# A change to a kernel

A Trainium2 kernel in Tile. Each change is traced through the code before it is run; then its result is given, and at the end why.

## The kernel

This version passes the check below. Parts that the changes do not touch are left out, as marked.

~~~python
from contextlib import ExitStack
import concourse.bass as bass
import concourse.tile as tile
from concourse import mybir
from concourse.bass import ds, ts
from concourse.masks import make_identity
from concourse._compat import with_exitstack
F32 = mybir.dt.float32
I32 = mybir.dt.int32
AF = mybir.ActivationFunctionType
ALU = mybir.AluOpType
AX = mybir.AxisListType
P = 128
# ... lines 14 to 27 left out
):
    nc = tc.nc
    B, C, T = x.shape
# ... lines 31 to 49 left out
    def matmul(*args, **kw):
        tc.keep_in_program_order(nc.tensor.matmul(*args, **kw))
    def transpose(*args):
        tc.keep_in_program_order(nc.tensor.transpose(*args))
# ... lines 54 to 60 left out
    dram = ctx.enter_context(tc.tile_pool(name="dram", bufs=1, space=bass.MemoryType.DRAM))
    products = {n: dram.tile([C, C], F32, name=f"product_{n}") for n in "mz"}
    weights = {"q": w[0], "k": w[1], "v": w[2], "p": w[3], **products}
    class GroupNorm:
        def __init__(self, layer, uid, pinned=False):
# ... lines 66 to 68 left out
        def half_stats(self, c, half, xh):
            if self.st[c] is None:
                self.st[c] = small.tile([P, 2, 6], F32, tag="bnst", bufs=8, name=f"bnst_{self.uid}_{c}")
            stats = nc.vector.bn_stats(self.st[c][:, half, :], xh)
            if self.pinned:
                tc.keep_in_program_order(stats)
        def end_stats(self, c):
            nc.vector.bn_aggr(self.mv[:, c, :], self.st[c])
        def stats(self, c, xt):
            for i in range(2):
                self.half_stats(c, i, xt[:, ts(i, HT)])
# ... lines 80 to 103 left out
        def apply(self, engine, dst, src, c):
            s, b = self.s[:, c : c + 1], self.b[:, c : c + 1]
            if engine is nc.scalar:
                tc.keep_in_program_order(nc.scalar.activation(dst, src, AF.Identity, bias=b, scale=s))
            else:
                engine.tensor_scalar(dst, src, s, b, ALU.mult, ALU.add)
    def left_sums(lo, hi, s124, add, sub):
        n = len(lo)
        s1, s2, s4 = ([f(j) for j in range(n)] for f in s124)
        a11, a21, a12, a22 = [l[0] for l in lo], [l[1] for l in lo], [h[0] for h in hi], [h[1] for h in hi]
        steps = [lambda j=j: add(s1[j], a21[j], a22[j]) for j in range(n)]
        steps += [lambda j=j: sub(s2[j], s1[j], a11[j]) for j in range(n)]
        steps += [lambda j=j: sub(a21[j], a11[j], a21[j]) for j in range(n)]
        steps += [lambda j=j: sub(s4[j], a12[j], s2[j]) for j in range(n)]
        return {1: a11, 2: a12, 3: s4, 4: a22, 5: s1, 6: s2, 7: a21}, steps
    def right_sums(lo, hi, t124, sub):
# ... lines 120 to 122 left out
        steps = [lambda j=j: sub(t1[j], b12[j], b11[j]) for j in range(n)]
        steps += [lambda j=j: sub(t2[j], b22[j], t1[j]) for j in range(n)]
        steps += [lambda j=j: sub(b12[j], b22[j], b12[j]) for j in range(n)]
        steps += [lambda j=j: sub(t4[j], b21[j], t2[j]) for j in range(n)]
        return {1: b11, 2: b21, 3: b22, 4: t4, 5: t1, 6: t2, 7: b12}, steps
    def main_path(ctx):
        big = ctx.enter_context(tc.tile_pool(name="big", bufs=NBIG))
        wpool = ctx.enter_context(tc.tile_pool(name="wpool", bufs=3))
# ... lines 131 to 135 left out
        def big_tile(name, shape=(P, T)):
            return big.tile(list(shape), F32, tag="big", name=name)
        def pair_tile(name):
            return big_tile(name, (P, 2, HT))
# ... lines 140 to 143 left out
        def psum_pools(stage, bufs):
            finish()
            ps_stack.close()
            ps_pools[:] = [
                ps_stack.enter_context(
                    tc.tile_pool(name=f"ps_{stage}_{n}", bufs=bufs, space=bass.MemoryType.PSUM)
                ) for n in "abc"
            ]
        def load_x(b, c, what):
            t = big_tile(f"{what}_{b}_{c}")
            nc.sync.dma_start(t, x[b, c * P : (c + 1) * P, :])
            return t
        background = []
        def run_background(n):
            for _ in range(min(n, len(background))):
                background.pop(0)()
# ... lines 160 to 163 left out
        def wino(uid, mm, done, middle=(6, 2, 5, 7), hooks=(), after=(), back=2):
            hooks = list(hooks)
# ... lines 166 to 172 left out
            def step(p):
# ... lines 174 to 193 left out
                run_background(back)
                for f in hooks.pop(0) if hooks else ():
                    f()
            step(1)
            finish()
            for p in middle:
                step(p)
            tail.extend([lambda: step(4), lambda: step(3), *after])
        wdram = {n: dram.tile([P, 7, 2, C // 2], F32, name=f"sums_{n}") for n in weights}
        def weight_factors(t):
            return {p: t[:, ORDER.index(p), :, :] for p in range(1, 8)}
        def prepare(n):
            t = wpool.tile([P, 7, 2, C // 2], F32, tag="w", name=f"prepare_{n}")
            half = lambda kh, mh: weights[n][ts(kh, C // 2), ts(mh, C // 2)].rearrange("(k p) m -> p k m", p=P)
            f = weight_factors(t)
            for p, kh, mh in ((1, 0, 0), (7, 0, 1), (4, 1, 1), (2, 1, 0)):
                nc.sync.dma_start(f[p], half(kh, mh))
            _, steps = left_sums(
                [(f[1], f[7])], [(f[2], f[4])], (lambda j: f[5], lambda j: f[6], lambda j: f[3]),
                lambda *a: tc.keep_in_program_order(nc.vector.tensor_add(*a)),
                lambda *a: tc.keep_in_program_order(nc.vector.tensor_sub(*a)),
            )
# ... lines 216 to 222 stand in the diff
            a11, a21, a12, a22 = quarter(0, 0), quarter(0, 1), quarter(1, 0), quarter(1, 1)
            s1, s2, s3, s4 = (u[:, i, :, :] for i in range(4))
            for dst, x, y, op in (
                (s1, a21, a22, ALU.add), (s2, s1, a11, ALU.subtract), (s3, a11, a21, ALU.subtract),
                (s4, a12, s2, ALU.subtract),
            ):
                tc.keep_in_program_order(nc.gpsimd.tensor_tensor(dst, x, y, op))
# ... lines 230 to 238 stand in the diff
            if uses:
                n = uses.pop(0)
                t = wpool.tile([P, 7 * C], F32, tag="w", name=f"w_{n[0]}_{len(uses)}")
                if isinstance(n, tuple):
                    t = t.rearrange("p (i j m) -> p i j m", i=4, j=7)
                    i = n[1]
                    t = t[:, : 4 - i]
                    nc.sync.dma_start(t, wdram2[n[0]][:, 4 * i : 4 + 3 * i])
                else:
                    t = t.rearrange("p (i k m) -> p i k m", i=7, k=2)
                    nc.sync.dma_start(t, wdram[n])
                loaded.append((n, t))
        def weight_part(n):
            name, t = loaded.pop(0)
            assert name == n
            return t
        def weight(n):
            return weight_factors(weight_part(n))
        def image_factors(h, uid, sub=nc.vector.tensor_sub):
            tiles = [pair_tile(f"t{i}_{uid}") for i in (1, 2, 4)]
            halves = lambda t: (t[:, :HT], t[:, HT:])
            return right_sums(
                [halves(t) for t in h[:2]], [halves(t) for t in h[2:]],
                [lambda j, t=t: t[:, j, :] for t in tiles], sub,
            )
        def by_channel(wf, hf, uid, done, **kw):
            def mm(p, i, ps, start):
                for k in range(2):
                    matmul(ps, wf[p][:, k, ts(i, P)], hf[p][k], start=start and k == 0, stop=k == 1, skip_group_check=True)
            wino(uid, mm, done, **kw)
        def by_token(wf, hf, name, **kw):
            out = [big_tile(f"{name}_{j}", (P, 2, C)) for j in range(NS // 2)]
            def mm(p, i, ps, start):
                for jj in range(2):
                    for k in range(2):
                        matmul(
                            ps[:, ts(jj, C // 2)], hf[p][k][:, ts(2 * i + jj, P)], wf[p][:, k, :],
                            start=start and (jj, k) == (0, 0), stop=(jj, k) == (1, 1), skip_group_check=True,
                        )
            def done(i, r, c, ps, u):
                dst = out[2 * c + i][:, :, ts(r, C // 2)]
                src = ps.rearrange("p (a b) -> p a b", a=2)
                if u is None:
                    nc.scalar.copy(dst, src)
                else:
                    nc.vector.tensor_add(dst, src, u.rearrange("p (a b) -> p a b", a=2))
            wino(name, mm, done, **kw)
            return out
        def biased(out, bias):
            def done(i, r, c, ps, u):
                oc = 2 * r + i
                dst = out[oc][:, ts(c, HT)]
                if u is None:
                    nc.scalar.activation(dst, ps, AF.Identity, bias=bias[:, oc : oc + 1])
                else:
                    nc.vector.scalar_tensor_tensor(dst, ps, bias[:, oc : oc + 1], u, ALU.add, ALU.add)
            return done
        def channel_tiles(name):
            return [big_tile(f"{name}_{c}") for c in range(KC)]
        def conv(wf, hf, bias, name, **kw):
            out = channel_tiles(name)
            by_channel(wf, hf, name, biased(out, bias), **kw)
            return out
        def inner_factors(hf, uid, pin=lambda ins: ins):
            f, steps = {}, []
            for p in ORDER:
                t = big_tile(f"inner{p}_{uid}", (P, 4, 2 * P))
                t1, t2, t3, t4 = (t[:, i, :] for i in range(4))
                b11, b12, b21, b22 = (hf[p][k][:, ts(i, 2 * P)] for k in range(2) for i in range(2))
                f[p] = {1: b11, 2: b21, 3: b22, 4: t4, 5: t1, 6: t2, 7: t3}
                def make(ops=((t1, b12, b11), (t2, b22, t1), (t3, b22, b12), (t4, b21, t2))):
                    for dst, x, y in ops:
                        pin(nc.gpsimd.tensor_tensor(dst, x, y, ALU.subtract))
                steps.append(make)
            return f, steps
        def query_factors(f, uid):
            t = big_tile(f"inner_{uid}", (P, 4, 2 * P))
            s1, s2, s3, s4 = (t[:, i, :] for i in range(4))
            a11, a21, a12, a22 = (f[k][:, ts(i, 2 * P)] for k in range(2) for i in range(2))
            for dst, x, y, op in (
                (s1, a21, a22, ALU.add), (s2, s1, a11, ALU.subtract), (s3, a11, a21, ALU.subtract),
                (s4, a12, s2, ALU.subtract),
            ):
                tc.keep_in_program_order(nc.gpsimd.tensor_tensor(dst, x, y, op))
            return {1: a11, 2: a12, 3: s4, 4: a22, 5: s1, 6: s2, 7: s3}
        def inner_steps(uid, parity, k, mm, add, y, x, extra, after7, final, early=()):
# ... lines 325 to 354 left out
                    extra(1, 1, True, False)
                elif j == 7:
                    mm(ps["b"], 7, False)
                    add(y(1, 1), ps["b"], [tmp["c5"]])
                    extra(1, 1, False, True)
                elif j == 3:
                    mm(ps["c"], 3, False)
                    add(y(0, 1), ps["c"], [tmp["u2"]])
                    extra(0, 1, False, True)
                elif j == 4:
                    mm(ps["b"], 4, False)
                    put(y(1, 0), "b", (1, 0))
                    extra(1, 0, True, True)
                run_background(1)
            step(1)
            finish()
            for g in early:
                g()
            for j in (6, 2, 5, 7):
                step(j)
            for g in after7:
# ... lines 376 to 382 stand in the diff
                if len(places) == 2 and places[0][0] == places[1][0] and places[0][1] < places[1][1]:
                    t = out[2 * places[0][0] + r].rearrange("p (c q n) -> p c q n", c=2, q=2)
                    return [t[:, :, cc, :]]
                return [
                    out[2 * i + r].rearrange("p (c q n) -> p c q n", c=2, q=2)[:, c : c + 1, cc, :] for i, c in places
                ]
            def add(dst, ps, x):
                n = max(len(dst), len(x))
                for i in range(n):
                    d = dst[i] if len(dst) == n else dst[0][:, i : i + 1, :]
                    psi = ps[:, i : i + 1, :] if n > 1 else ps
                    xi = x[i] if len(x) == n else x[0][:, i : i + 1, :]
                    if isinstance(d, tuple):
                        d, oc = d
                        nc.vector.scalar_tensor_tensor(d, psi, bias[:, oc : oc + 1], xi, ALU.add, ALU.add)
                    else:
                        nc.vector.tensor_add(d, psi, xi)
            def more(dst, x, y, r, cc):
                (d,), (x,), (y,) = (blocks([at], r, cc) for at in (dst, x, y))
                nc.gpsimd.tensor_tensor(d, x, y, ALU.add)
            def biased_half(i, c):
                if bias is not None:
                    for r in range(2):
                        oc = 2 * i + r
                        t = out[oc][:, ts(c, HT)]
                        tc.keep_in_program_order(nc.scalar.activation(t, t, AF.Identity, bias=bias[:, oc : oc + 1]))
            def pair(s, products, y, x, final):
                def written(r, cc):
                    to = blocks(y, r, cc)
                    if s < 3 or bias is None:
                        return to
                    return [(t, 2 * i + r) for t, (i, _) in zip(to, y)]
# ... lines 415 to 421 stand in the diff
                            more((0, 1), (0, 1), (1, 1), r, cc)
                        if done:
                            more((1, 1), (1, 0), (1, 1), r, cc)
                inner_steps(
                    f"{name}_{s}", s % 2, len(products), mm, add, written, x and (lambda *at: blocks(x, *at)),
                    extra, hooks.pop(0) if hooks else (), final,
                )
            weights2 = [weight_part((n, 0))]
            pair(0, (1, 5), [(1, 0), (1, 1)], None, [])
            pair(1, (2, 6), [(0, 0), (0, 1)], [(1, 0), (1, 0)], [load_weight, lambda: biased_half(0, 0)])
            weights2.append(weight_part((n, 1)))
            pair(2, (7,), [(1, 0)], [(0, 1)], [lambda: biased_half(1, 1)])
            pair(3, (3, 4), [(0, 1), (1, 0)], [(0, 1), (1, 0)], [load_weight, *after])
            return out
        def reciprocals(total, uid, across, queue=nc.sync):
            sums = acc_tile(f"sums_{uid}")[:, : 2 * P].rearrange("p (a b) -> p a b", a=2)
            for i in range(4):
                matmul(sums[ts(i, 32), :, :], ones[:, :32], total[:, :, ts(i, P)], start=True, stop=True)
            rc = rpool.tile([P, 2, P], F32, tag="rc", name=f"rc_{uid}")
            nc.vector.reciprocal(rc, sums)
            nc.vector.tensor_tensor(low_recs, low_recs, rc, ALU.min)
# ... lines 443 to 450 left out
            else:
                r = rpool.tile([P, HT], F32, tag="r", name=f"r_{uid}")
                for j in range(2):
                    row = rows[j : j + 1].rearrange("j i n -> j (i n)")
                    queue.dma_start(r[ts(j, 64), :], row.to_broadcast([64, HT]))
            return r
        def attention0(b, q, k, v, a, extra):
            n = 0
            for hp in range(KC):
                for tb in (0, 1) if hp < KC - 1 else (1, 0):
                    uid = f"0_{b}_{hp}_{tb}"
                    total = pair_tile(f"sum_{uid}")
                    es = []
                    for s in range(NS):
                        sc = ps_pools[(0, 2, 1)[n % 3]].tile([P, 2, HT], F32, tag="sc", name=f"sc_{uid}_{s}")
                        n += 1
                        for j in range(2):
                            matmul(
                                sc[:, j, :], k[hp][ts(j, 64), ts(s, P)], q[hp][ts(j, 64), ts(tb, HT)],
                                start=True, stop=True,
                            )
                        e = pair_tile(f"e_{uid}_{s}")
                        nc.scalar.activation(e, sc, AF.Exp, scale=(C // 8) ** -0.5)
                        if s == 1:
                            nc.vector.tensor_add(total, es[0], e)
                        elif s > 1:
                            nc.vector.tensor_add(total, total, e)
                        es.append(e)
                    for f in extra.pop(0) if extra else ():
                        f()
                    av = acc_tile(f"av_{uid}")
# ... lines 482 to 488 stand in the diff
                        f()
                    dst = a[hp][:, ts(tb, HT)]
                    nc.scalar.copy(dst, av)
                    last = (hp, tb) == (KC - 1, 0)
                    r = reciprocals(total, uid, False, nc.scalar if last else nc.sync)
                    if not last:
                        nc.gpsimd.tensor_tensor(dst, dst, r, ALU.mult)
                    else:
                        scaled = lambda dst=dst, r=r: tc.keep_in_program_order(nc.vector.tensor_mul(dst, dst, r))
            assert not extra
            return scaled
        def scores1(f, gf, gsteps, first, uid, stats):
            scale = C**-0.5
            e = {(c, cc, r): pair_tile(f"e_{uid}_{c}{cc}{r}") for r in range(2) for c in range(2) for cc in range(2)}
            total = pair_tile(f"sum_{uid}")
            parts = [pair_tile(f"sum{r}_{uid}") for r in range(2)]
            g2 = {1: first}
            def factors(p):
                g2[p] = query_factors(gf[p], f"{p}_{uid}")
            def blocks(at, r, cc):
                return [e[at[1], cc, at[0]][:, :, ts(r, 2 * P)]]
            def add(dst, ps, x):
                nc.vector.tensor_add(dst[0], ps, x[0])
            def more(dst, x, y, r, cc):
                tc.keep_in_program_order(
# ... lines 514 to 518 left out
            def add_up(r, c):
                on = lambda dst, x, y: lambda: tc.keep_in_program_order(nc.gpsimd.tensor_tensor(dst, x, y, ALU.add))
# ... lines 521 to 526 left out
            def product(s, p, y, x, before, small, after7=(), final=()):
                def mm(ps, j, start):
                    for i in range(2):
                        matmul(
                            ps[:, i, :], f[p][j][:, ts(i, P)], g2[p][j], start=start and i == 0, stop=True, skip_group_check=True
# ... lines 532 to 537 left out
                inner_steps(
                    f"{uid}_{s}", s % 2, 2, mm, add, lambda *at: blocks(y, *at), x and (lambda *at: blocks(x, *at)),
                    extra, after7, final, [lambda: background.extend(small), *(lambda q=q: factors(q) for q in before)],
                )
            product(0, 1, (1, 0), None, [2], stats[:3] + gsteps[:2])
            product(1, 2, (0, 0), (1, 0), [5], gsteps[2:4], (), [lambda: exps(0, 0)])
            product(2, 5, (1, 1), None, [6, 4], gsteps[4:] + stats[3:5])
            product(3, 6, (1, 0), (1, 0), [7, 3], [])
            product(4, 7, (1, 0), (1, 0), [], stats[5:7])
            product(5, 3, (0, 1), (0, 1), [], stats[7:10] + add_up(0, 0), [lambda: exps(1, 1)], [lambda: exps(0, 1)])
            product(
                6, 4, (1, 0), (1, 0), [], stats[10:] + add_up(1, 1) + add_up(0, 1), (),
                [lambda: exps(1, 0), lambda: background.extend(add_up(1, 0) + steps)],
# ... lines 551 to 553 left out
            fs, steps = right_sums(
# ... lines 555 to 558 left out
            return total, {p: [x[:, i, :] for x in fs[p] for i in range(2)] for p in fs}
        def values1(b, zf, ef, r, xt, uid, hooks):
            def mm(p, i, ps, start):
                for k in range(4):
                    matmul(
                        ps, zf[p][k // 2][:, k % 2, ts(i, P)], ef[p][k], start=start and k == 0, stop=k == 3, skip_group_check=True
                    )
            def done(i, row, c, ps, u):
# ... lines 567 to 573 left out
                xh = xt[oc][:, ts(c, HT)]
                nc.vector.scalar_tensor_tensor(xh, o, obias[1][:, oc : oc + 1], xh, ALU.add, ALU.add)
                nc.sync.dma_start(out[b, oc * P : (oc + 1) * P, ts(c, HT)], xh)
            wino(f"av_{uid}", mm, done, middle=(2, 5, 6, 7), hooks=hooks, back=4)
        def raw(n, i):
            ts_ = [pair_tile(f"raw{n}_{h}") for h in range(2)]
            for kc in range(KC):
                nc.sync.dma_start(ts_[kc // 2][:, kc % 2, :], w[i, ts(kc, P), :])
# ... lines 582 to 587 left out
        def natural(wt, nm, banks):
# ... lines 589 to 591 left out
            for kc in range(KC):
                for o in range(KC):
                    transpose(pt[o][:, ts(kc, P)], wt[kc][:, ts(o, P)], ident)
            spread(lambda o, copy: tc.keep_in_program_order(copy(t[o], pt[o])), KC)
            return t
        def product(lhs, rhs, nm, hooks=()):
            hooks = dict(hooks)
            ts_ = [pair_tile(f"prod{nm}_{h}") for h in range(2)]
            for ic in range(KC):
                ps = ps_tile("a", f"ps_w{nm}_{ic}")
                for kc in range(KC):
                    matmul(ps, lhs[kc][:, ts(ic, P)], rhs[kc], start=(kc == 0), stop=(kc == KC - 1))
                    if ic * KC + kc in hooks:
                        hooks[ic * KC + kc]()
                nc.scalar.copy(ts_[ic // 2][:, ic % 2, :], ps)
                if ic % 2:
                    nc.sync.dma_start(
                        products[nm][ts(ic // 2, C // 2), :].rearrange("(kc p) o -> p kc o", p=P), ts_[ic // 2]
                    )
        def bias_products(lhs):
            n = len(lhs)
            ps = acc_tile("ps_bias")
            for kc in range(KC):
                for i, (m, vec) in enumerate(lhs):
                    matmul(ps[32 * i : 32 * i + 1, :], pcol(vec, kc), m[kc], start=(kc == 0), stop=(kc == KC - 1))
            row = big_tile("bias_rows")
            rows = dram.tile([n, C], F32, name="bias_rows_dram")
# ... lines 619 to 625 left out
        def prologue():
            raw_k = raw("k", 5)
            raw_q = raw("q", 4)
            h0 = [load_x(0, c, "h0") for c in range(KC)]
            first = {n: prepare(n) for n in "vqk"}
            wk = natural(raw_k, "k", ("a", "b"))
            wq = natural(raw_q, "q", ("c", "acc"))
            norm = GroupNorm(0, "0_0", pinned=True)
            for c in range(KC):
                norm.stats(c, h0[c])
            hf, steps = image_factors(h0, "h0_0")
            def normed():
                norm.affine(acc_tile("gvar_0_0")[:, :KC])
                for c in range(KC):
                    norm.apply(nc.scalar if c % 2 else nc.gpsimd, h0[c], h0[c], c)
            product(
                wq, wk, "m", {6: lambda: norm.group_mean(acc_tile("gmean_0_0")[:, :KC]), 9: normed},
            )
            raw_v = raw("v", 6)
            raw_p = raw("p", 7)
            for f in first["v"][1]:
                f()
            background.extend(steps)
            for n in "qk":
                background.extend(first[n][1])
# ... lines 651 to 657 stand in the diff
            q = conv(weight_factors(first["q"][0]), hf, pcols("bq0"), "q0_0")
            keep2("q", first["q"][0])
            keep2("k", first["k"][0])
            t, steps = prepare("m")
            k = conv(weight_factors(first["k"][0]), hf, pcols("bk0"), "k0_0", hooks=[[], [], [], [], steps])
            finish()
            keep2("m", t)
            raw_p0 = raw("p0", 3)
            wv = natural(raw_v, "v", "bc")
            norm1.group_mean(acc_tile("gmean_0_1")[:, :KC])
            product(wv, raw_p, "z")
            norm1.affine(acc_tile("gvar_0_1")[:, :KC])
            bias = bias_products([(wk, "bq1"), (raw_p, "bv1"), (raw_p0, "bv0")])
            later = []
            for n in "pz":
                t, steps = prepare(n)
                later.append(steps)
                later.append([lambda n=n, t=t: keep(n, t), load_weight])
            later.append([
                lambda: tc.keep_in_program_order(nc.vector.tensor_copy(ubias, bias[0])),
                lambda: tc.keep_in_program_order(nc.vector.tensor_add(obias[1], bias[1], pcols("bp1"))),
# ... lines 679 to 685 stand in the diff
        def load_again(b, c, what):
            t = big_tile(f"{what}_{b}_{c}")
            nc.sync.dma_start(t, spills[b][c])
            return t
        def all_background():
            run_background(len(background))
        def begun(load, norm, b, what):
            t = [None] * KC
            def start(c):
                t[c] = load(b, c, what)
            return (
# ... lines 697 to 702 stand in the diff
            def residual(i, r, c, ps, u):
                oc = 2 * r + i
                xh = xt[oc][:, ts(c, HT)]
                tc.keep_in_program_order(
                    nc.vector.scalar_tensor_tensor(xh, ps, obias[0][:, oc : oc + 1], xh, ALU.add, ALU.add)
                )
                if (r, c) == (1, 1):
                    rest.append(lambda: tc.keep_in_program_order(nc.vector.tensor_add(xh, xh, u)))
                elif u is not None:
                    nc.vector.tensor_add(xh, xh, u)
                stats.append(lambda: norm.half_stats(oc, c, xh))
                if c == 1 - r:
                    stats.append(lambda: norm.end_stats(oc))
            def add_rest():
                for f in rest:
                    f()
            def store():
                spills[b] = spool.tile([KC, P, T], F32, tag="spill", name=f"spill_{b}")
                for c in range(KC):
                    nc.sync.dma_start(spills[b][c], xt[c])
            by_channel(
                weight("p"), af, f"p_{b}", residual, middle=(5, 6, 7, 2), hooks=[[], [], hooks, [], [add_rest]],
                after=[load_weight, store],
            )
            return norm, stats
        def norm_hooks(norm, uid):
            return [
# ... lines 730 to 745 stand in the diff
                mean.append(lambda: norm.group_mean(acc_tile(f"gmean_0_{b + 1}")[:, :KC]))
                affine.append(lambda: norm.affine(acc_tile(f"gvar_0_{b + 1}")[:, :KC]))
            if hooks:
                k = conv2("k", f, None, f"k0_{b}", hooks)
                q = conv2("q", f, pcols("bq0"), f"q0_{b}", [[all_background], mean, affine])
            else:
                k = conv2("k", f, None, f"k0_{b}", [[all_background, *mean], [], [], affine])
                q = conv2("q", f, pcols("bq0"), f"q0_{b}")
            return q, k
        def layer1_scores(b, inner):
            g = conv2("m", inner, ubias, f"g1_{b}")
            stiles = [pair_tile(f"sg{i}_{b}") for i in (1, 2, 4)]
            halves = lambda t: (t[:, :HT], t[:, HT:])
            gf, gsteps = left_sums(
                [halves(t) for t in g[:2]], [halves(t) for t in g[2:]],
                [lambda j, t=t: t[:, j, :] for t in stiles], nc.vector.tensor_add, nc.vector.tensor_sub,
            )
            return gf, gsteps
        def layer1_rest(b, inner, gf, gsteps, stats, hooks, ahead):
            first = query_factors(gf[1], f"1_1_{b}")
            total, ef = scores1(inner, gf, gsteps, first, f"1_{b}", stats)
            state = {}
            def sums():
                state["r"] = reciprocals(total, f"1_{b}", True)
            z = by_token(
                weight("z"), hf, f"z1_{b}", hooks=[*hooks, [sums]], back=3,
                after=[load_weight, lambda: background.extend(zsteps)],
            )
            all_background()
            xt = [load_again(b, c, "x") for c in range(KC)]
            stiles = [big_tile(f"sz{i}_{b}", (P, 2, 2, C // 2)) for i in (1, 2, 4)]
# ... lines 777 to 781 left out
            values1(b, zf, ef, state["r"], xt, f"1_{b}", ahead)
        for b in range(B):
            extra = [[] for _ in range(2 * 2 * KC)]
            for i, fs in enumerate(later):
                extra[i] += fs
            later = []
            h, loads, applies = [], [], []
            if b > 0:
                h, loads, applies = begun(load_again, norm1, b - 1, "h1")
            elif B > 1:
                h, loads, applies = begun(load_x, norm0, 1, "h0")
            for f in loads:
                f()
            for i, f in enumerate(applies):
                extra[2 * i + 1].append(f)
            a = channel_tiles(f"a0_{b}")
            here = lambda *t: tc.keep_in_program_order(nc.vector.tensor_sub(*t))
            af, steps = image_factors(a, f"a_{b}", here)
            if b > 0:
                hf, t = image_factors(h, f"h1_{b - 1}", here)
                for i, fs in enumerate((t[:1], t[1:2], (t[2], t[4]), (t[6], t[3]), (t[5], t[7]), steps[:2], steps[2:4])):
# ... lines 803 to 841 stand in the diff
                all_background()
                norm1, stats = projection(0, af, xt)
                finish()
                background.extend(stats)
                for f in sum(norm_hooks(norm1, "1_0"), []):
                    f()
                h, loads, applies = begun(load_again, norm1, 0, "h1")
                for f in loads + applies:
                    f()
        hf, steps = image_factors(h, f"h1_{B - 1}")
        inner, sums2 = inner_factors(hf, f"h1_{B - 1}")
        for f in steps + sums2:
            f()
        gf, gsteps = layer1_scores(B - 1, inner)
        layer1_rest(B - 1, inner, gf, gsteps, [], [[]] * 4, ())
        finish()
        good = small.tile([P, 2], F32, tag="good", name="good")
        for i, (t, op, limit, within) in enumerate(
            ((low_recs, ALU.min, RECIPROCALS_MIN, ALU.is_ge), (all_recs, ALU.add, RECIPROCALS_MAX, ALU.is_le))
        ):
            extreme = small.tile([P, 1], F32, tag="extreme", name=f"extreme{i}")
# ... lines 863 to 866 left out
        ps = acc_tile("ps_good")
        matmul(ps[0:1, 0:1], both, ones[:, 0:1], start=True, stop=True)
        nc.vector.tensor_scalar(flag, ps[0:1, 0:1], -1.0, float(P), ALU.mult, ALU.add)
    def general_path(b, ctx):
        imgs = ctx.enter_context(tc.tile_pool(name="gimg", bufs=1))
# ... lines 872 to 875 left out
        wpool = ctx.enter_context(tc.tile_pool(name="gw", bufs=2))
        def weight(n):
            t = wpool.tile([P, KC, C], F32, tag="w", name=f"g_w_{n}")
            nc.sync.dma_start(t, weights[n].rearrange("(kc p) o -> p kc o", p=P))
            return t
        def acc_tile(name):
            return ps_acc.tile([P, HT], F32, tag="acc", name=name)
        def normed(layer, xt):
            norm = GroupNorm(layer, f"general_{layer}")
            for c in range(KC):
                norm.stats(c, xt[c])
            norm.group_mean(acc_tile(f"g_gmean_{layer}")[:, :KC])
            norm.affine(acc_tile(f"g_gvar_{layer}")[:, :KC])
            h = [imgs.tile([P, T], F32, tag=f"h{c}", name=f"g_h{layer}_{c}") for c in range(KC)]
            for c in range(KC):
                norm.apply(nc.vector, h[c], xt[c], c)
            return h
        def by_channel(wt, h, biases, name):
            t = [qkpool.tile([P, T], F32, tag=f"{name}{oc}", name=f"g_{name}_{oc}") for oc in range(KC)]
            for oc in range(KC):
                for th in range(2):
                    ps = acc_tile(f"g_ps_{name}_{oc}_{th}")
                    for kc in range(KC):
                        nc.tensor.matmul(
                            ps, wt[:, kc, ts(oc, P)], h[kc][:, ts(th, HT)], start=(kc == 0), stop=(kc == KC - 1)
                        )
                    nc.vector.tensor_scalar(t[oc][:, ts(th, HT)], ps, biases[:, oc : oc + 1], None, ALU.add)
            return t
        def by_token(wt, h, name):
            t = qkpool.tile([P, NS, C], F32, tag="v", name=f"g_{name}")
            for s in range(NS):
                ps = acc_tile(f"g_ps_{name}_{s}")
                for kc in range(KC):
                    nc.tensor.matmul(ps, h[kc][:, ts(s, P)], wt[:, kc, :], start=(kc == 0), stop=(kc == KC - 1))
                nc.vector.tensor_copy(t[:, s, :], ps)
            return t
        def softmax_transposed(score, scale, uid):
            sc = ps_sc.tile([P, T], F32, tag="sc", name=f"g_sc_{uid}")
            for sh in range(2):
                score(sc[:, ts(sh, HT)], sh)
# ... lines 916 to 921 left out
            nc.scalar.activation(e, sc, AF.Exp, bias=ntop, scale=scale, accum_out=rsum)
# ... lines 923 to 926 left out
            for g in range(NS // 4):
                pt = acc_tile(f"g_tr_{uid}_{g}")
                for j in range(4):
                    nc.tensor.transpose(pt[:, ts(j, P)], e[:, ts(4 * g + j, P)], ident)
                nc.vector.tensor_copy(eT[:, ts(g, 4), :], pt.rearrange("p (a b) -> p a b", a=4))
            return eT
        xt = [imgs.tile([P, T], F32, tag=f"x{c}", name=f"g_x_{c}") for c in range(KC)]
        for c in range(KC):
            nc.sync.dma_start(xt[c], x[ds(b, 1), c * P : (c + 1) * P, :].rearrange("b p t -> (b p) t"))
        h = normed(0, xt)
        q = by_channel(weight("q"), h, pcols("bq0"), "q")
        k = by_channel(weight("k"), h, pcols("bk0"), "k")
        v = by_token(weight("v"), h, "v0")
        a = [qkpool.tile([P, T], F32, tag=f"a{c}", name=f"g_a_{c}") for c in range(KC)]
        for hp in range(KC):
            for t in range(NS):
                ps = acc_tile(f"g_av0_{hp}_{t}")
                for j in range(2):
                    rows = slice(j * 64, (j + 1) * 64)
                    def score(dst, sh, rows=rows):
                        nc.tensor.matmul(dst, q[hp][rows, ts(t, P)], k[hp][rows, ts(sh, HT)], start=True, stop=True)
                    eT = softmax_transposed(score, (C // 8) ** -0.5, f"0_{hp}_{t}_{j}")
                    for s in range(NS):
                        nc.tensor.matmul(
                            ps[rows, :P], v[:, s, hp * P + j * 64 : hp * P + (j + 1) * 64], eT[:, s, :],
                            start=(s == 0), stop=(s == NS - 1),
                        )
                nc.vector.tensor_copy(a[hp][:, ts(t, P)], ps[:, :P])
        wp = weight("p")
        for oc in range(KC):
            for th in range(2):
                ps = acc_tile(f"g_ps_p_{oc}_{th}")
                for kc in range(KC):
                    nc.tensor.matmul(
                        ps, wp[:, kc, ts(oc, P)], a[kc][:, ts(th, HT)], start=(kc == 0), stop=(kc == KC - 1)
                    )
                xh = xt[oc][:, ts(th, HT)]
                nc.vector.scalar_tensor_tensor(xh, ps, obias[0][:, oc : oc + 1], xh, ALU.add, ALU.add)
        h = normed(1, xt)
        g = by_channel(weight("m"), h, ubias, "q")
        z = by_token(weight("z"), h, "z1")
        for t in range(NS):
            def score(dst, sh):
                for kc in range(KC):
                    nc.tensor.matmul(
                        dst, g[kc][:, ts(t, P)], h[kc][:, ts(sh, HT)], start=(kc == 0), stop=(kc == KC - 1)
                    )
            eT = softmax_transposed(score, C**-0.5, f"1_{t}")
            for c in range(KC):
                ps = acc_tile(f"g_av1_{t}_{c}")
                for s in range(NS):
                    nc.tensor.matmul(
                        ps[:, :P], z[:, s, ts(c, P)], eT[:, s, :], start=(s == 0), stop=(s == NS - 1)
                    )
                xq = xt[c][:, ts(t, P)]
                nc.vector.scalar_tensor_tensor(xq, ps[:, :P], obias[1][:, c : c + 1], xq, ALU.add, ALU.add)
        for c in range(KC):
            nc.sync.dma_start(out[ds(b, 1), c * P : (c + 1) * P, :].rearrange("b p t -> (b p) t"), xt[c])
# ... lines 985 to 988 left out
    with tc.If(failed > 0):
        with tc.For_i(0, B, 1) as b, ExitStack() as general_ctx:
            general_path(b, general_ctx)
def kernel(**inputs):
# ... lines 993 to 996 left out
    B, C, H, W = x.shape
# ... lines 998 to 1009 left out
    for i, n in enumerate((C // 32, C // 8)):
        for g in range(P // n):
            gmat[i, g * n : (g + 1) * n, g * n : (g + 1) * n] = 1.0 / n
    arrays = {
        "in_x": np.ascontiguousarray(x.reshape(B, C, H * W)),
# ... lines 1015 to 1019 left out
    args = [nc.dram_tensor(n, a.shape, mybir.dt.from_np(a.dtype), kind="ExternalInput").ap() for n, a in arrays.items()]
    args.append(nc.dram_tensor("out", (B, C, H * W), F32, kind="ExternalOutput").ap())
# ... lines 1022 to 1024 left out
    return np.asarray(r.results[0]["out"]).reshape(B, C, H, W)
~~~

## The check

Each version is built for the chip and then run in the instruction-level simulator with its race detector on. The run must end, and the outputs must be finite and agree with the reference within bounds. A version can fail by a data race, a semaphore race, a deadlock, NaN or inf, wrong values, a read of memory that it has not written, or a refusal by the build. The simulator fills memory that was never written with NaN and refuses most reads of bytes that still belong to an earlier tile. Tile gives a tile its slot at its first write; tiles of one tag take their slots in the order in which the code first writes them, while other ready work may be reordered; a deadlock over slots is found when the kernel is built. The race detector takes semaphore waits and drains, with what follows from them, as order. Queue order serves between TensorE's matmuls and transposes, except in the row-tile case below; on another engine it does not order a compute instruction's write after an earlier compute instruction's read, whatever the distance. It also counts as data races, when nothing orders them, two engines on one PSUM bank and 32-partition quadrant, reads included; two matmuls from different row tiles of one tiling mode into one bank and quadrant; and two Pool instructions in which different Q7 cores both read or both write the same 16 partitions, the cores being counted from each operand's start partition. A wait on an engine's compute instruction covers its earlier compute instructions. Most reads of SBUF or PSUM bytes last written under another tensor's name are refused, padding included.

## Change 1, to the kernel above

~~~diff
--- before.py
+++ after.py
@@ -216,7 +216,7 @@
             return t, steps
         def keep(n, t):
             nc.sync.dma_start(wdram[n], t)
-        wdram2 = {n: dram.tile([P, 7, 7, P], F32, name=f"sums2_{n}") for n in "qkm"}
+        wdram2 = {n: dram.tile([P, 7, 7, P], F32, name=f"sums2_{n}") for n in "qkmv"}
         def keep2(n, t):
             u = wpool.tile([P, 4, 7, P], F32, tag="w", name=f"prepare2_{n}")
             quarter = lambda k, i: t[:, :, k, ts(i, P)]
@@ -230,9 +230,10 @@
             for j, f in enumerate((a11, a12, s4, a22, s1, s2, s3)):
                 nc.sync.dma_start(wdram2[n][:, :, j, :], f)
         twice = {n: [(n, 0), (n, 1)] for n in wdram2}
-        uses = ["v", "p", *twice["k"], *twice["q"]] if B > 1 else ["p"]
+        layer0 = [*twice["v"], *twice["k"], *twice["q"]]
+        uses = ["p", *layer0] if B > 1 else ["p"]
         for b in range(1, B):
-            uses += ["p", *twice["m"], "z"] + (["v", *twice["k"], *twice["q"]] if b + 1 < B else [])
+            uses += ["p", *twice["m"], "z"] + (layer0 if b + 1 < B else [])
         uses += [*twice["m"], "z"]
         loaded = []
         def load_weight():
@@ -376,7 +377,7 @@
                 g()
             tail.extend([lambda: step(3), lambda: step(4)])
             tail.extend(final)
-        def conv2(n, f, bias, name, hooks=(), after=()):
+        def conv2(n, f, bias, name, hooks=(), after=(), by_tokens=False):
             out = channel_tiles(name)
             hooks = list(hooks)
             def blocks(places, r, cc):
@@ -415,7 +416,15 @@
                 w = weights2[s // 2][:, (0, 2, 0, 1)[s] :]
                 def mm(ps, j, start):
                     for i, p in enumerate(products):
-                        matmul(ps[:, i, :], w[:, i, j - 1, :], f[p][j], start=start and i == 0, stop=True, skip_group_check=True)
+                        wt = w[:, i, j - 1, :]
+                        if not by_tokens:
+                            matmul(ps[:, i, :], wt, f[p][j], start=start and i == 0, stop=True, skip_group_check=True)
+                            continue
+                        for h in range(2):
+                            matmul(
+                                ps[:, i, ts(h, P)], f[p][j][:, ts(h, P)], wt,
+                                start=start and (i, h) == (0, 0), stop=True, skip_group_check=True,
+                            )
                 def extra(r, cc, read, done):
                     if products == (7,):
                         if read:
@@ -482,7 +491,7 @@
                     for s in range(NS):
                         for j in range(2):
                             matmul(
-                                av[ts(j, 64), :], v[s // 2][:, s % 2, hp * P + j * 64 : hp * P + (j + 1) * 64],
+                                av[ts(j, 64), :], v(s, 2 * hp + j),
                                 es[s][:, j, :], start=(s == 0), stop=(s == NS - 1),
                             )
                     for f in extra.pop(0) if extra else ():
@@ -651,7 +660,7 @@
             v = by_token(weight_factors(first["v"][0]), hf, "v0_0", middle=(2, 5, 6, 7), back=4)
             finish()
             run_background(len(background))
-            keep("v", first["v"][0])
+            keep2("v", first["v"][0])
             x1 = [load_x(1, c, "x1") for c in range(KC)] if B > 1 else []
             norm1 = GroupNorm(0, "0_1")
             background.extend(lambda c=c: norm1.stats(c, x1[c]) for c in range(len(x1)))
@@ -679,7 +688,7 @@
                 lambda: tc.keep_in_program_order(nc.vector.tensor_add(obias[0], bias[2], pcols("bp0"))),
                 load_weight,
             ])
-            return v, q, k, norm1, later
+            return lambda s, head: v[s // 2][:, s % 2, ts(head, 64)], q, k, norm1, later
         psum_pools("first", 2)
         v, q, k, norm0, later = prologue()
         spills = {}
@@ -697,6 +706,19 @@
                 t, [lambda c=c: start(c) for c in range(KC)],
                 [lambda c=c: norm.apply(nc.scalar, t[c], t[c], c) for c in range(KC)],
             )
+        def factors_ahead(h, loads, applies, uid):
+            made, hooks = {}, [[] for _ in range(5)]
+            def begin():
+                for f in loads:
+                    f()
+                hf, t = image_factors(h, uid)
+                made["inner"], inner = inner_factors(hf, uid)
+                hooks[1] += applies[:1]
+                hooks[2] += [applies[1], inner[0], *t[:2]]
+                hooks[3] += [*applies[2:], inner[1], *t[2:4]]
+                hooks[4] += [*inner[2:4], lambda: background.extend([*t[4:6], *inner[4:6], *t[6:], inner[6]])]
+            hooks[0].append(begin)
+            return hooks, made
         def projection(b, af, xt, hooks=()):
             norm = GroupNorm(1, f"1_{b}", pinned=b > 0)
             stats, rest = [], []
@@ -730,16 +752,14 @@
                 [], [all_background], [lambda: norm.group_mean(acc_tile(f"gmean_{uid}")[:, :KC])],
                 [lambda: norm.affine(acc_tile(f"gvar_{uid}")[:, :KC])],
             ]
-        def values(b, hf, hooks=()):
-            inner, steps = inner_factors(hf, f"h0_{b}")
-            background.extend(steps)
+        def values(b, f, hooks=()):
             norm = None
             if b + 1 < B:
                 norm = GroupNorm(0, f"0_{b + 1}")
                 for c in range(KC):
                     background.append(lambda c=c: norm.stats(c, load_x(b + 1, c, "ahead")))
-            v = by_token(weight("v"), hf, f"v0_{b}", middle=(2, 5, 6, 7), hooks=hooks, back=4, after=[load_weight])
-            return v, inner, norm
+            v = conv2("v", f, None, f"v0_{b}", hooks, by_tokens=True)
+            return lambda s, head: v[head // 2][:, s * P + head % 2 * 64 : s * P + head % 2 * 64 + 64], norm
         def keys_and_queries(b, f, norm, hooks):
             mean, affine = [], []
             if norm:
@@ -803,39 +823,38 @@
                     extra[2 * i + 3] += fs
             elif B > 1:
                 hf, t = image_factors(h, "h0_1", here)
-                for i, fs in enumerate((t[:2], (t[2], t[4]), (t[6], t[3]), (t[5], t[7]))):
+                for i, fs in enumerate((t[:2], (t[2], t[4]), (t[6], t[3]), (t[5], t[7], *steps[:2]), steps[2:4])):
                     extra[2 * i + 7] += fs
             psum_pools(f"attention_{b}", 1)
             scaled = attention0(b, q, k, v, a, extra)
-            if b > 0:
+            if B > 1:
                 for f in steps[4:7]:
                     f()
             psum_pools(f"products_{b}", 2)
             xt = [load_x(b, c, "x") for c in range(KC)]
-            if b > 0:
-                inner, sums2 = inner_factors(hf, f"h1_{b - 1}", tc.keep_in_program_order)
+            if B > 1:
+                inner, sums2 = inner_factors(hf, f"h1_{b - 1}" if b > 0 else "h0_1", tc.keep_in_program_order)
                 for f in sums2:
                     f()
                 norm1, stats = projection(b, af, xt, [scaled, steps[7]])
+            if b > 0:
                 gf, gsteps = layer1_scores(b - 1, inner)
                 _, _, mean, affine = norm_hooks(norm1, f"1_{b}")
                 if b + 1 < B:
                     h, loads, applies = begun(load_x, norm0, b + 1, "h0")
+                    ahead, made = factors_ahead(h, loads, applies, f"h0_{b + 1}")
                 else:
                     h, loads, applies = begun(load_again, norm1, b, "h1")
-                ahead = [loads, *([f] for f in applies)]
+                    ahead = [loads, *([f] for f in applies)]
                 layer1_rest(b - 1, inner, gf, gsteps, stats, [[], mean, [], affine], ahead)
                 if b + 1 < B:
-                    hf, steps = image_factors(h, f"h0_{b + 1}")
-                    background.extend(steps)
-                    v, f, norm0 = values(b + 1, hf)
-                    q, k = keys_and_queries(b + 1, f, norm0, ())
+                    v, norm0 = values(b + 1, made["inner"])
+                    q, k = keys_and_queries(b + 1, made["inner"], norm0, ())
             elif B > 1:
-                v, f, norm0 = values(1, hf, [[], [], [], [], [*steps[:7], scaled, steps[7]]])
-                norm1, stats = projection(0, af, xt)
+                v, norm0 = values(1, inner)
                 hooks = norm_hooks(norm1, "1_0")
                 hooks[0].append(lambda: background.extend(stats))
-                q, k = keys_and_queries(1, f, norm0, hooks)
+                q, k = keys_and_queries(1, inner, norm0, hooks)
             else:
                 for f in (*steps[:7], scaled, steps[7]):
                     f()
~~~

### Trace

1. Hunks in order.
- H1: `wdram2` gains a DRAM tile for "v", shape [P,7,7,P].
- H2: `uses` becomes "p", v0, v1, k0, k1, q0, q1; this sets the load order of `wpool` tag "w" (bufs=3).
- H3/H4: `conv2` gains `by_tokens`; swapped matmul operands, output `ps[:, i, ts(h, P)]`.
- H5: `attention0` takes `v(s, 2*hp+j)` as the stationary operand.
- H6: `keep("v")` becomes `keep2("v")`, one more "w" tile (`prepare2_v`).
- H7: the prologue returns v as a lambda.
- H8: new `factors_ahead`, touching tag "big" tiles, hook lists and `background`.
- H9: `values` uses `conv2` on inner factors.
- H10: main loop; projection(0) moves before values(1), inner factors are made earlier, `steps[:4]` join `extra` at b=0.

2. Weight order (H2). The prologue's `later` holds two `load_weight` calls for "pz" and one more in the last list, as far as printed. They load p, (v,0), (v,1). At b=0, projection pops p, and its `after` loads (k,0). conv2 v pops (v,0), queues one load at pair 1, pops (v,1), queues one at pair 3. Each pop is matched by one load, so three stay ahead. At b>0 the consumers are p, m0, m1, z, v0, v1, k0, k1, q0, q1, which equals the list. `assert name == n` holds.

3. Slots of tag "w". Before the change the three were v, p, (k,0), and the fourth load came in the tail of the v product, after the last read of v. Now it comes in projection's tail after steps 4 and 3, the last reads of p. Inside conv2, `load_weight` is in pair 1's `final`, after the last reads of `weights2[0]`. No load waits on a later reader.

4. Slots in the prologue (H6). `first` holds three "w" tiles: v, q, k. `keep2("v")` first-writes `u` of tag "w" with `tensor_tensor(dst, x, y)` reading `t` = first["v"][0]. Is a slot free? All three are live: v is read by this very instruction, q by the `conv` for q0_0 and by `keep2("q")`, k by `keep2("k")` and its `conv`.

5. What could free one? The call `wpool.tile(..., tag="w")` prints no `bufs` override, so the count is 3. Tile q is released after its last reader. `keep2("q")` reads it while writing `prepare2_q`, a tile of the same tag first written after `prepare2_v` in code order. So q is not released until `prepare2_q` has a slot, which follows `prepare2_v`. Tile k likewise waits on `prepare2_k`. Tile v is released only after `keep2("v")` has read it: the s1..s4 ops write `u` while reading quarters of `t`. One qualification: `keep2("q")` also has DMAs and ops that read `t` without writing `u`, but the last readers include the writers of `u`, so release still needs the slot.

6. Does the passing code agree with this count? There `keep("v")` is one DMA out and frees v's slot. `keep2("q")` takes that slot (q, k, u), then u frees. `keep2("k")` takes one. `prepare("m")` takes one beside k. `keep2("m")` holds m and u, with k freed after its conv. The peak is exactly 3, consistent with bufs=3. The change needs v, q, k and `prepare2_v` at once, which is 4. The cycle: `prepare2_v` waits for a slot; v waits for `prepare2_v`'s writes; q and k wait on `prepare2_q` and `prepare2_k`, ordered behind `prepare2_v`. No schedule breaks it, and a slot deadlock shows at build.

7. Is `u` really written in place of a fresh slot? `u = wpool.tile([P, 4, 7, P], F32, tag="w", ...)` is 4·7·128·4 = 14336 bytes per partition, the same as `prepare`'s 7·2·256·4 = 14336. It is a full tile of the tag and needs its own slot. The diff does not touch the `bufs=3` line.

8. by_tokens matmuls (H4). `f[p][j]` is [128, 256]; the half is [128,128] stationary, `wt` is [128,128] moving. The output is 128 fp32 columns at i·256 + h·128, within one bank. `start` only on (0,0): the Trainium skill, "PSUM — Partial Sum Buffer", says the first start clears the bank's bits and later groups on disjoint columns overwrite, then accumulate. The four regions are disjoint, so this is sound.

9. Layout of v (H9, H5). A product block is now transposed: partitions are tokens of half h, columns channels. `out[2*i + r]` viewed as (c q n) gets column c·512 + cc·256 + h·128 + channel. Token block s = 4c + 2cc + h gives offset s·128. Channel block 2i + r = head // 2. For s=7, head=7: tile 3, columns 960..1024, in bounds. For s=0, head=0: tile 0, columns 0..64. The sums are elementwise and `bias` is None, so values match. The prologue lambda `ts(head, 64)` with head = 2hp+j equals hp·128 + j·64.

10. Steps at b=0 (H10). `extra` has 16 lists; indices 7, 9, 11, 13, 15. `steps[:2]` at index 13 subtract halves of a[0] and a[1], finished by trip 3; `steps[2:4]` at 15 read a[0], a[1] second halves too. `steps[4:7]` read a[2], a[3] after attention, and `scaled, steps[7]` go to projection, as the b>0 path does; of the eight steps, only step 7 reads a[3]'s first half. `inner_factors` follows all eight `t` steps.

11. `factors_ahead` (H8). `hooks[1] += ...` mutates inner lists after `wino` shallow-copies the outer list, so they are seen. `inner[0]` is placed before `t[:2]` and after two applies, which suits p=1 (b11 of h[0], h[1]). `inner[1]` follows all applies, suiting p=2. The value of `ORDER` is left out, so `inner[2:4]` after `t[:4]` and the background drain before conv2 v cannot be closed. A wrong order would give an unwritten read or wrong values, only at run time.

12. Tag "big": seven inner tiles and more are now live during values1 and projection. NBIG is left out, so the count cannot be formed; any shortfall would also be a slot deadlock.

13. Weighing. The fourth live "w" tile in the prologue (steps 4 to 7) is certain on every schedule and is met at build, before anything runs. The `ORDER` question and "big" pressure are only possible, and the first comes later. The forecast is a deadlock over `wpool` slots at `keep2("v")`.

Verdict before the run: it deadlocks (chance of passing: 5 in 100).

### Result

The version deadlocked.

~~~text
DeadlockException: Deadlock detected!
Tile prepare2_v_403 (needed by I-404, InstTensorTensor from kernel.py::229) is waiting for a slot of tag 'w' of pool 'wpool' (bufs=3); all of that tag's slots are held by prepare_k_154, prepare_q_149, prepare_v_144.
If the tiles on a line above must be live at the same time, raise bufs= for their tag or give some of them another tag.
  line 1041, in kernel: with tile.TileContext(nc) as tc:
~~~

## Trying a fix

Steps 4 to 7 found it: `prepare2_v_403`, needed by I-404, is the fourth tile of tag 'w' against bufs=3, held by `prepare_k_154`, `prepare_q_149` and `prepare_v_144`. Since v's factors have no later reader, its sums can overwrite their own quarters, with no new slot.

~~~diff
--- before.py
+++ after.py
@@ -219,14 +219,19 @@
         wdram2 = {n: dram.tile([P, 7, 7, P], F32, name=f"sums2_{n}") for n in "qkmv"}
         def keep2(n, t):
-            u = wpool.tile([P, 4, 7, P], F32, tag="w", name=f"prepare2_{n}")
             quarter = lambda k, i: t[:, :, k, ts(i, P)]
             a11, a21, a12, a22 = quarter(0, 0), quarter(0, 1), quarter(1, 0), quarter(1, 1)
-            s1, s2, s3, s4 = (u[:, i, :, :] for i in range(4))
+            if n == "v":
+                s1, s2, s3, s4 = a22, a11, a21, a12
+            else:
+                u = wpool.tile([P, 4, 7, P], F32, tag="w", name=f"prepare2_{n}")
+                s1, s2, s3, s4 = (u[:, i, :, :] for i in range(4))
+            for j, f in ((0, a11), (1, a12), (3, a22)):
+                nc.sync.dma_start(wdram2[n][:, :, j, :], f)
             for dst, x, y, op in (
-                (s1, a21, a22, ALU.add), (s2, s1, a11, ALU.subtract), (s3, a11, a21, ALU.subtract),
+                (s1, a21, a22, ALU.add), (s3, a11, a21, ALU.subtract), (s2, s1, a11, ALU.subtract),
                 (s4, a12, s2, ALU.subtract),
             ):
                 tc.keep_in_program_order(nc.gpsimd.tensor_tensor(dst, x, y, op))
-            for j, f in enumerate((a11, a12, s4, a22, s1, s2, s3)):
+            for j, f in ((2, s4), (4, s1), (5, s2), (6, s3)):
                 nc.sync.dma_start(wdram2[n][:, :, j, :], f)
         twice = {n: [(n, 0), (n, 1)] for n in wdram2}
~~~

With no `prepare2_v`, the prologue again peaks at three 'w' tiles: v's slot passes to `prepare2_q` once the stores are done. Each quarter is stored before it is overwritten, and `s3` now precedes `s2`, which replaces `a11`. The seven results are unchanged. The open risks are a shortage of 'big' slots in `factors_ahead`, since `NBIG` is left out, and the left-out `ORDER`; both were hidden behind the first deadlock. Chance of passing: 77 in 100.

The patched version passed the check.

The run confirms that `keep2("v")` without a tile of its own ends the deadlock. The patch cures the fault for the check; it was not run on a chip. "Each quarter is stored before it is overwritten" is false: `a21` is read, but never stored. `ORDER` was no open risk, since the printed pairs fix it. Given up is overlap: `s1`, `s2` and `s4` of v each wait for the store of the quarter that they overwrite. q, k and m were reordered too, needlessly.

## Why change 1 failed

A tile keeps its slot until its last reader is done, and a tile of the same tag first written later in the code cannot free one for an earlier tile. The rule comes from the check's account of slots and from the holders that the message lists.

Before the change these lines were protected because `keep("v", ...)` was a single DMA out of v's tile. It needed no slot, so one came free before `keep2("q")` first wrote its own `u`.

On a chip. The build stops while the instructions are being ordered, so no program exists and nothing reaches a chip.

The trace in hindsight. Steps 4 to 6 decide the case, but one clause of step 5 is false. All four ops of `keep2("q")` write `u`; only its DMAs of `a11`, `a12` and `a22` read `t` without writing `u`.

Two other steps hold a false clause, and neither bears on the deadlock. Step 10 says that `steps[2:4]` read the second halves of a[0] and a[1]; they are `sub(t2[j], b22[j], t1[j])`, and `b22` comes from `hi`, so they read a[2] and a[3]. Step 11 matches `inner[1]` to p=2 and says that the order cannot be closed. The pairs (1, 5), (2, 6), (7,), (3, 4) of `conv2` with the slices `(0, 2, 0, 1)[s]` fix `ORDER` as 1, 5, 2, 6, 7, 3, 4, so `inner[1]` is p=5, which reads `t1` and follows `t[:2]`.

Step 12 left the "big" count open. The patched version keeps `uses`, `factors_ahead`, the `by_tokens` matmuls and the main loop, adds no "big" tile and passed, so for the check's inputs neither doubt was a fault in the simulator. `factors_ahead` is called only where `B` is above 2, and the value of `B` is not printed, so the pass alone does not show that it ran.

To carry over. When a plain copy-out of a pool tile is replaced by a helper that allocates a scratch tile of the same tag while reading the source, count the tiles of that tag live at the helper's first write against `bufs`, including those whose last readers need a later slot of the tag.
